# Per-group depth of the mask-column fusion (shorter for the first row group, longer for the rest) across the Vector and Tensor engine code, with a simplified condition in the Scalar phase helper

A Trainium2 kernel in raw Bass, reviewed for correctness before it was run.

## The reference

~~~python
import numpy as np
import jax
import jax.numpy as jnp
def _softmax(x, axis=-1):
    return jax.nn.softmax(x, axis=axis)
def _gelu(x):
    return jax.nn.gelu(x, approximate=True)
def _silu(x):
    return jax.nn.silu(x)
def _sigmoid(x):
    return jax.nn.sigmoid(x)
def _layernorm(x, axis=-1, eps=1e-05):
    m = jnp.mean(x, axis=axis, keepdims=True)
    v = jnp.var(x, axis=axis, keepdims=True)
    return (x - m) / jnp.sqrt(v + eps)
def _scatter_add(tgt, idx, src, axis=0):
    return tgt.at[idx].add(src)
def _segment_sum(src, seg, n):
    return jax.ops.segment_sum(src, seg, n)
kernel_name = 'mk_adj_preln_d1_adj_r2_474416'
def setup_inputs(seed: int=0):
    np.random.seed(seed)
    _w = jnp.asarray
    def _rec_inputs():
        import jax
        import jax.numpy as jnp
        _gk = jax.random.key(seed)
        x = -9.806e-05 + 1 * jax.random.normal(jax.random.fold_in(_gk, 1), (4096, 64), jnp.float32)
        _a = jax.random.bernoulli(jax.random.fold_in(_gk, 2), 0.00390625, (4096, 4096))
        _af = _a.astype(jnp.float32)
        adj = _af
        return (x, adj)
    x, adj = _rec_inputs()
    def _L0_gnn_setup():
        import jax, jax.numpy as jnp
        import numpy as np
        N, D_IN, D_OUT = (4096, 64, 64)
        MAX_NEIGH = 100
        DECAY = 0.5
        key = jax.random.key(seed)
        k1, k2, k3, k4 = jax.random.split(key, 4)
        stdv = 1.0 / np.sqrt(D_OUT)
        inputs = {'input': jax.random.normal(k1, (N, D_IN), dtype=jnp.float32), 'adj': jax.random.randint(k2, (N, N), 0, 2).astype(jnp.float32), 'weight': jax.random.uniform(k3, (D_IN, D_OUT), minval=-stdv, maxval=stdv, dtype=jnp.float32), 'bias': jax.random.uniform(k4, (D_OUT,), minval=-stdv, maxval=stdv, dtype=jnp.float32)}
        return inputs
    _L0_gnn_all = _L0_gnn_setup()
    _L0_gnn_in = {k: v for k, v in _L0_gnn_all.items() if k in ('weight', 'bias')}
    del _L0_gnn_all
    return {'x': x, 'adj': adj, 'L0_gnn_weight': _L0_gnn_in['weight'], 'L0_gnn_bias': _L0_gnn_in['bias']}
def reference(x, adj, L0_gnn_weight, L0_gnn_bias):
    import jax
    import jax.numpy as jnp
    def _L0_gnn_ref(input, adj, weight, bias):
        import jax, jax.numpy as jnp
        import numpy as np
        N, D_IN, D_OUT = (4096, 64, 64)
        MAX_NEIGH = 100
        DECAY = 0.5
        support = input @ weight
        mask = (adj != 0).astype(support.dtype)
        rank = jnp.cumsum(mask, axis=1)
        deg = rank[:, -1:]
        k = jnp.minimum(deg, float(MAX_NEIGH))
        pos = rank - (deg - k)
        w = mask * jnp.where(pos > 0, DECAY ** (k - pos), 0.0)
        out = w @ support + bias
        return out
    h = jnp.maximum(_layernorm(x, axis=-1), 0.0)
    x = x + _L0_gnn_ref(h, adj, L0_gnn_weight, L0_gnn_bias)
    return x
_drawn_inputs = setup_inputs
def setup_inputs(seed=0):
    import zlib
    import numpy as np
    out = dict(_drawn_inputs(seed))
    spreads = {}
    factors = {}
    for name, (base, spread) in spreads.items():
        noise = np.random.default_rng([zlib.crc32(name.encode()), seed]).standard_normal(out[name].shape)
        drawn = base * np.exp(spread * noise) if base else spread * noise
        out[name] = jnp.asarray(drawn.astype(out[name].dtype))
    for name, factor in factors.items():
        out[name] = (out[name] * factor).astype(out[name].dtype)
    return out
~~~

## The kernel before

This version passed the check below.

~~~python
import concourse.bass as bass
from concourse import mybir
from contextlib import ExitStack
def gnn_decay_kernel(nc, x, adj, weight, bias, out):
    fp32 = mybir.dt.float32
    bf16 = mybir.dt.bfloat16
    i16 = mybir.dt.int16
    ALU = mybir.AluOpType
    ACT = mybir.ActivationFunctionType
    AX = mybir.AxisListType
    N, D = x.shape
    P = 128
    T = N // P
    NT = N // P
    GT = 4
    NG = NT // GT
    NC = GT
    LAG = T // 2
    AHEAD = 5
    TURN = 8
    MAX_NEIGH = 100
    STEP = 128.0
    OWN = 128 * STEP
    FUSED = 6
    SCALE = 2.0 ** (127 - MAX_NEIGH)
    EPS = 1e-5
    LEVELS = T.bit_length() - 1
    RND = 4
    RT = T // RND
    ROUNDS = range(RND - 1, -1, -1)
    adj_t = adj.rearrange("(n q) j -> n q j", q=P)
    out_p = out.rearrange("(m k q) d -> m q k d", q=P, k=2)
    ctx = ExitStack()
    with ctx:
        def sb(name, shape, dt):
            return ctx.enter_context(nc.sbuf_tensor(name, shape, dt))
        def pb(name, shape, dt):
            return ctx.enter_context(nc.psum_tensor(name, shape, dt))
        def sem(name):
            return ctx.enter_context(nc.semaphore(name))
        adj_f = sb("adj_f", [P, GT, N], fp32)
        masks = sb("masks", [P, 2, GT, N], bf16)
        part_sums = [sb(f"part_sums{l}", [P, 2 * P, T >> (l + 1)], bf16) for l in range(LEVELS - 1)]
        totals = sb("totals", [P, 2, GT, P], bf16)
        totals_t = sb("totals_t", [P, 2, GT, P], bf16)
        w_t = sb("w_t", [P, NC, 2, P], bf16)
        support = sb("support", [P, T, 3, D], bf16)
        x_rows = sb("x_rows", [P, NT, D], fp32)
        xb = x_rows
        bias_b = sb("bias_b", [P, D], fp32)
        sum_a = sb("sum_a", [P, 2, D], fp32)
        sum_b = sb("sum_b", [P, 2, D], fp32)
        x_cols = sb("x_cols", [P, T, D], fp32)
        cen = sb("cen", [P, T, D], fp32)
        h = x_cols
        h_t = sb("h_t", [P, T // 2, P], fp32)
        rest = sb("rest", [P, T, D], fp32)
        sq = rest
        row_sum = sb("row_sum", [P, T], fp32)
        mean = sb("mean", [P, T], fp32)
        sq_sum = sb("sq_sum", [P, T], fp32)
        var_eps = sb("var_eps", [P, T], fp32)
        std, rough, newton_a, newton_b = (sb(n, [P, T], fp32) for n in ("std", "rough", "newton_a", "newton_b"))
        rstd = sb("rstd", [P, T], fp32)
        w2 = sb("w2", [P, P], fp32)
        ident_f = sb("ident_f", [P, P], fp32)
        ident = sb("ident", [P, P], bf16)
        diag_past = sb("diag_past", [P, P], bf16)
        behind = sb("behind", [P, P], bf16)
        ones = sb("ones", [P, P], bf16)
        offset = sb("offset", [P, P], bf16)
        chain = [pb(f"chain{c}", [P, 512], fp32) for c in range(NC)]
        acc = pb("acc", [P, 2, 2, 512], fp32)
        def support_ps(n):
            return (chain[2], chain[3], acc[:, 1, 0, :], acc[:, 1, 1, :])[n]
        x_loaded = sem("x_loaded")
        rows_loaded = sem("rows_loaded")
        weight_loaded = sem("weight_loaded")
        adj_loaded = [sem(f"adj_loaded{k}") for k in range(GT)]
        zeroed = sem("zeroed")
        w2_zeroed = sem("w2_zeroed")
        consts_ready = sem("consts_ready")
        ln_step = sem("ln_step")
        sum_ready = sem("sum_ready")
        mean_ready = sem("mean_ready")
        cen_ready = sem("cen_ready")
        sq_ready = sem("sq_ready")
        std_ready = sem("std_ready")
        h_ready = sem("h_ready")
        h_turned = sem("h_turned")
        h_t_ready = sem("h_t_ready")
        support_ps_ready = sem("support_ps_ready")
        high_ready = sem("high_ready")
        rest_ready = sem("rest_ready")
        low_ready = sem("low_ready")
        middle_ready = sem("middle_ready")
        mask_ready = sem("mask_ready")
        halved = sem("halved")
        fused = sem("fused")
        totals_ready = sem("totals_ready")
        totals_turned = sem("totals_turned")
        totals_t_ready = sem("totals_t_ready")
        chain_ready = [sem(f"chain_ready{c}") for c in range(NC)]
        w_ready = [sem(f"w_ready{c}") for c in range(NC)]
        pair_ready = sem("pair_ready")
        low_added = sem("low_added")
        middle_added = sem("middle_added")
        rows_done = sem("rows_done")
        stored = sem("stored")
        block = ctx.enter_context(nc.Block())
        @block.sync
        def _(sp):
            sp.dma_start(x_cols[:, :, :], x.rearrange("(p t) d -> p t d", t=T)).then_inc(x_loaded, 16)
            for k in range(GT):
                sp.dma_start(adj_f[:, k, :], adj_t[k]).then_inc(adj_loaded[k], 16)
            with sp.Fori(1, NG) as g:
                for k in range(GT):
                    sp.wait_ge(mask_ready, GT * g + (k + 1 - GT))
                    sp.dma_start(adj_f[:, k, :], adj_t[GT * g + k]).then_inc(adj_loaded[k], 16)
            with sp.Fori(0, 2 * NG) as q:
                sp.wait_ge(rows_done, q + 2)
                sp.dma_start(out_p[q], xb[:, bass.ds(2 * q, 2), :]).then_inc(stored, 16)
            sp.wait_ge(stored, 16 * 2 * NG)
        @block.gpsimd
        def _(pool):
            nc.gpsimd.memset(w2[:, :], 0.0).then_inc(w2_zeroed, 1)
            nc.gpsimd.memset(ident_f[:, :], 0.0).then_inc(zeroed, 1)
            nc.gpsimd.memset(ident[:, :], 0.0).then_inc(zeroed, 1)
            nc.gpsimd.memset(diag_past[:, :], 0.0).then_inc(zeroed, 1)
            nc.gpsimd.memset(behind[:, :], -STEP / OWN).then_inc(zeroed, 1)
            nc.gpsimd.memset(ones[:, :], 1.0).then_inc(consts_ready, 1)
            nc.gpsimd.memset(offset[:, :], -(OWN - MAX_NEIGH * STEP) / P).then_inc(consts_ready, 1)
            pool.wait_ge(zeroed, 4)
            for m, value in ((ident_f, 1.0), (ident, 1.0), (diag_past, -(OWN + STEP) / OWN)):
                nc.gpsimd.affine_select(out=m[:, :], in_=m[:, :], compare_op=ALU.not_equal, fill=value, base=0,
                                        pattern=[[-1, P]], channel_multiplier=1).then_inc(consts_ready, 1)
            nc.gpsimd.affine_select(out=behind[:, :], in_=behind[:, :], compare_op=ALU.is_gt, fill=0.0, base=0,
                                    pattern=[[-1, P]], channel_multiplier=1).then_inc(consts_ready, 1)
            pool.wait_ge(mean_ready, 1)
            nc.gpsimd.tensor_tensor(cen[:, :, :], x_cols[:, :, :], mean[:, :].unsqueeze(2).to_broadcast([P, T, D]),
                                    ALU.subtract).then_inc(cen_ready, 1)
            pool.wait_ge(ln_step, 7)
            pool.wait_ge(cen_ready, 1)
            for r in ROUNDS:
                ts = slice(r * RT, (r + 1) * RT)
                nc.gpsimd.tensor_tensor(h[:, ts, :], cen[:, ts, :],
                                        rstd[:, ts].unsqueeze(2).to_broadcast([P, RT, D]),
                                        ALU.mult).then_inc(h_ready, 1)
            for n, r in enumerate(ROUNDS):
                ts = slice(r * RT, (r + 1) * RT)
                if n < 2:
                    pool.wait_ge(middle_ready, n + 1)
                else:
                    pool.wait_ge(rest_ready, n + 1)
                    nc.gpsimd.tensor_copy(support[:, ts, 1, :], rest[:, ts, :]).then_inc(middle_ready, 1)
                    pool.wait_ge(middle_ready, n + 1)
                nc.gpsimd.tensor_tensor(support[:, ts, 2, :], rest[:, ts, :], support[:, ts, 1, :],
                                        ALU.subtract).then_inc(low_ready, 1)
            pool.wait_ge(rows_loaded, 32)
            nc.gpsimd.tensor_tensor(xb[:, :, :], x_rows[:, :, :],
                                    bias_b[:, :].unsqueeze(1).to_broadcast([P, NT, D]),
                                    ALU.add).then_inc(rows_done, 1)
        @block.scalar
        def _(act):
            act.wait_ge(w2_zeroed, 1)
            act.dma_start(w2[0:D, 0:D], weight).then_inc(weight_loaded, 16)
            act.dma_start(w2[D:2 * D, D:2 * D], weight).then_inc(weight_loaded, 16)
            act.dma_start(bias_b[:, :], bias.rearrange("(a d) -> a d", a=1).to_broadcast([P, D]))\
               .then_inc(rows_loaded, 16)
            act.wait_ge(cen_ready, 1)
            nc.scalar.activation(sq[:, :, :], cen[:, :, :], ACT.Square).then_inc(sq_ready, 1)
            act.wait_ge(ln_step, 2)
            nc.scalar.activation(std[:, :], var_eps[:, :], ACT.Sqrt).then_inc(std_ready, 1)
            def turn_h(n):
                r = ROUNDS[n]
                act.wait_ge(h_turned, n + 1)
                nc.scalar.activation(h_t[:, 4 * r:4 * r + 4, :],
                                     acc[:, 1, n % 2, :].rearrange("p (a b) -> p a b", a=4),
                                     ACT.Relu).then_inc(h_t_ready, 1)
            def high_part(n):
                r = ROUNDS[n]
                act.wait_ge(support_ps_ready, n + 1)
                nc.scalar.activation(support[:, r * RT:(r + 1) * RT, 0, :],
                                     support_ps(n).rearrange("p (t d) -> p t d", d=D),
                                     ACT.Copy, scale=SCALE).then_inc(high_ready, 1)
            def middle_part(n):
                ts = slice(ROUNDS[n] * RT, (ROUNDS[n] + 1) * RT)
                act.wait_ge(rest_ready, n + 1)
                nc.scalar.activation(support[:, ts, 1, :], rest[:, ts, :], ACT.Copy).then_inc(middle_ready, 1)
            for n in range(RND + 1):
                if n < RND:
                    turn_h(n)
                if n:
                    high_part(n - 1)
                if n == RND - 1:
                    act.dma_start(x_rows[:, :, :], x.rearrange("(n q) d -> q n d", q=P)).then_inc(rows_loaded, 16)
            def turn_out(v, i):
                b, p = i // 2 % 2, i % 2
                act.wait_ge(totals_turned, 4 * v + (i + 1))
                nc.scalar.activation(totals_t[:, b, 2 * p:2 * p + 2, :],
                                     acc[:, b, p, 6 * D:6 * D + P].bitcast(bf16).rearrange("p (k i) -> p k i", k=2),
                                     ACT.Copy).then_inc(totals_t_ready, 1)
            def weigh(c, n, slot):
                act.wait_ge(chain_ready[c], n + 1)
                nc.scalar.activation(w_t[:, c, slot, :].bitcast(i16), chain[c][:, :P],
                                     ACT.Relu).then_inc(w_ready[c], 1)
            def phase(v, i, first, last):
                for n in range(LAG):
                    if n == LAG - AHEAD + 1 and not isinstance(v, int) or (
                            n == LAG - AHEAD + 1 and isinstance(v, int) and i + 1 < 2 * NG):
                        turn_out(v, i + 1)
                    for c in range(NC):
                        m = LAG * (i - c // 2) + n
                        if not (first and c >= 2) and not (last and c < 2):
                            weigh(c, 4 * LAG * v + m, m % 2)
            turn_out(0, 0)
            middle_part(0)
            middle_part(1)
            phase(0, 0, True, False)
            for i in (1, 2, 3):
                phase(0, i, False, False)
            with act.Fori(0, NG // 2 - 2) as v:
                for i in (4, 5, 6, 7):
                    phase(v, i, False, False)
            for i in range(2 * NG - 4, 2 * NG + 1):
                phase(0, i, False, i == 2 * NG)
        @block.vector
        def _(dve):
            dve.wait_ge(x_loaded, 16)
            nc.vector.reduce_sum(row_sum[:, :], x_cols[:, :, :], AX.X).then_inc(sum_ready, 1)
            dve.wait_ge(sum_ready, 1)
            nc.vector.tensor_scalar(mean[:, :], row_sum[:, :], 1.0 / D, None, ALU.mult).then_inc(mean_ready, 1)
            def mask(v, i, h2):
                b, k, g = i // 2 % 2, i % 2 * 2 + h2, i // 2
                dve.wait_ge(adj_loaded[k], 32 * v + 16 * (g + 1))
                if g >= 2:
                    dve.wait_ge(chain_ready[k], 2 * T * v + T * (g - 1))
                nc.vector.tensor_scalar(masks[:, b, k, :], adj_f[:, k, :], 0.0, OWN,
                                        ALU.not_equal, ALU.mult).then_inc(mask_ready, 1)
            def tiles(i):
                b, p = i // 2 % 2, i % 2
                return masks[:, b, 2 * p:2 * p + 2, :].rearrange("q k (p t) -> q (k p) t", t=T)
            def halve(v, i, l):
                b, p = i // 2 % 2, i % 2
                half = T >> (l + 1)
                if l:
                    dve.wait_ge(halved, 4 * (LEVELS - 1) * v + ((LEVELS - 1) * i + l))
                    src = part_sums[l - 1]
                else:
                    dve.wait_ge(mask_ready, 8 * v + 2 * (i + 1))
                    src = tiles(i)
                if half > 1:
                    nc.vector.tensor_tensor(part_sums[l][:, :, :], src[:, :, 0:half], src[:, :, half:2 * half],
                                            ALU.add).then_inc(halved, 1)
                else:
                    nc.vector.tensor_tensor(totals[:, b, 2 * p:2 * p + 2, :].rearrange("q k p -> q (k p)"),
                                            src[:, :, 0], src[:, :, 1], ALU.add).then_inc(totals_ready, 1)
            def fuse(i):
                m = tiles(i)
                nc.vector.scalar_tensor_tensor(out=m[:, :, 0:FUSED], in0=m[:, :, 1:FUSED + 1],
                                               scalar=-(OWN + STEP) / OWN, in1=m[:, :, 0:FUSED], op0=ALU.mult,
                                               op1=ALU.add).then_inc(fused, 1)
            def combine(v, i, part):
                b, p = i // 2 % 2, i % 2
                ps = acc[:, b, p, 0:6 * D].rearrange("q (k s d) -> q k s d", k=2, s=3)
                rows = xb[:, bass.ds(8 * v + 2 * i, 2), :]
                if part == 0:
                    dve.wait_ge(pair_ready, 4 * v + (i + 1))
                    nc.vector.tensor_tensor(sum_a[:, :, :], ps[:, :, 2, :], rows, ALU.add).then_inc(low_added, 1)
                if part == 1:
                    dve.wait_ge(low_added, 4 * v + (i + 1))
                    nc.vector.tensor_tensor(sum_b[:, :, :], ps[:, :, 1, :], sum_a[:, :, :],
                                            ALU.add).then_inc(middle_added, 1)
                if part == 2:
                    dve.wait_ge(middle_added, 4 * v + (i + 1))
                    nc.vector.tensor_tensor(rows, ps[:, :, 0, :], sum_b[:, :, :], ALU.add).then_inc(rows_done, 1)
            def rest_part(n):
                ts = slice(ROUNDS[n] * RT, (ROUNDS[n] + 1) * RT)
                dve.wait_ge(high_ready, n + 1)
                nc.vector.scalar_tensor_tensor(
                    out=rest[:, ts, :], in0=support_ps(n).rearrange("p (t d) -> p t d", d=D), scalar=SCALE,
                    in1=support[:, ts, 0, :], op0=ALU.mult, op1=ALU.subtract).then_inc(rest_ready, 1)
            def rstd_rows():
                dve.wait_ge(sq_ready, 1)
                nc.vector.reduce_sum(sq_sum[:, :], sq[:, :, :], AX.X).then_inc(ln_step, 1)
                dve.wait_ge(ln_step, 1)
                nc.vector.tensor_scalar(var_eps[:, :], sq_sum[:, :], 1.0 / D, EPS, ALU.mult, ALU.add)\
                    .then_inc(ln_step, 1)
                dve.wait_ge(std_ready, 1)
                nc.vector.reciprocal(rough[:, :], std[:, :]).then_inc(ln_step, 1)
                dve.wait_ge(ln_step, 3)
                nc.vector.tensor_tensor(newton_a[:, :], rough[:, :], rough[:, :], ALU.mult).then_inc(ln_step, 1)
                dve.wait_ge(ln_step, 4)
                nc.vector.tensor_tensor(newton_b[:, :], newton_a[:, :], var_eps[:, :], ALU.mult).then_inc(ln_step, 1)
                dve.wait_ge(ln_step, 5)
                nc.vector.tensor_scalar(newton_a[:, :], newton_b[:, :], -0.5, 1.5, ALU.mult, ALU.add)\
                    .then_inc(ln_step, 1)
                dve.wait_ge(ln_step, 6)
                nc.vector.tensor_tensor(rstd[:, :], newton_a[:, :], rough[:, :], ALU.mult).then_inc(ln_step, 1)
            mask(0, 0, 0)
            rstd_rows()
            mask(0, 0, 1)
            for l in range(LEVELS):
                halve(0, 0, l)
            rest_part(0)
            rest_part(1)
            def pair(v, i):
                mask(v, i, 0)
                mask(v, i, 1)
                for l in range(LEVELS):
                    halve(v, i, l)
                    if i >= 4 and l == 1:
                        fuse(i)
                    if i >= 4 and 1 <= l <= 3:
                        combine(v, i - 4, l - 1)
            pair(0, 1)
            rest_part(2)
            rest_part(3)
            fuse(0)
            fuse(1)
            for i in (2, 3):
                pair(0, i)
                fuse(i)
            dve.wait_ge(rows_done, 1)
            with dve.Fori(0, NG // 2 - 1) as v:
                for i in (4, 5, 6, 7):
                    pair(v, i)
            for i in range(4):
                for part in range(3):
                    combine(NG // 2 - 1, i, part)
        @block.tensor
        def _(pe):
            pe.wait_ge(consts_ready, 5)
            def turn_h(n):
                pe.wait_ge(h_ready, n + 1)
                if n >= 2:
                    pe.wait_ge(h_t_ready, n - 1)
                for q in range(4):
                    t = ROUNDS[n] * RT + 2 * q
                    last = nc.tensor.transpose(acc[:, 1, n % 2, q * P:(q + 1) * P],
                                               h[:, t:t + 2, :].rearrange("p t d -> p (t d)"), ident_f[:, :])
                last.then_inc(h_turned, 1)
            def make_support(n):
                pe.wait_ge(h_t_ready, n + 1)
                for q in range(4):
                    last = nc.tensor.matmul(support_ps(n)[:, q * P:(q + 1) * P], h_t[:, 4 * ROUNDS[n] + q, :],
                                            w2[:, :], start=True, stop=True)
                last.then_inc(support_ps_ready, 1)
            pe.wait_ge(weight_loaded, 32)
            for n in range(RND + 1):
                if n < RND:
                    turn_h(n)
                if n:
                    make_support(n - 1)
            def turn_totals(u, j, p):
                q = 2 * j + p
                pe.wait_ge(totals_ready, 4 * u + (q + 1))
                if q >= 3:
                    pe.wait_ge(rows_done, 4 * u + (q - 2))
                for k in (2 * p, 2 * p + 1):
                    at = 6 * D + k % 2 * P // 2
                    last = nc.tensor.transpose(acc[:, j % 2, p, at:at + P // 2].bitcast(bf16), totals[:, j % 2, k, :],
                                               ident[:, :])
                last.then_inc(totals_turned, 1)
            def columns(b, c, s):
                return masks[:, b, c, :].rearrange("q (p t) -> q p t", t=T)[:, :, T - 1 - s]
            def count(u, j, c, s):
                b = j % 2
                if s == 0:
                    pe.wait_ge(totals_t_ready, 4 * u + (2 * j + c // 2 + 1))
                if not (isinstance(u, int) and u == 0 and j == 0 and s == 0):
                    pe.wait_ge(w_ready[c], 2 * T * u + (T * j + s))
                if s == T - FUSED:
                    pe.wait_ge(fused, 4 * u + (2 * j + c // 2 + 1))
                if s == 0:
                    nc.tensor.matmul(chain[c][:, :P], behind[:, :], totals_t[:, b, c, :],
                                     start=True, stop=False, skip_group_check=True)
                    nc.tensor.matmul(chain[c][:, :P], offset[:, :], ones[:, :],
                                     start=False, stop=False, skip_group_check=True)
                elif s < T - FUSED:
                    nc.tensor.matmul(chain[c][:, :P], columns(b, c, s - 1), diag_past[:, :],
                                     start=False, stop=False, skip_group_check=True)
                nc.tensor.matmul(chain[c][:, :P], columns(b, c, s), ident[:, :],
                                 start=False, stop=True, skip_group_check=True).then_inc(chain_ready[c], 1)
            def product(b, c, s):
                at = c % 2 * 3 * D
                mm = nc.tensor.matmul(acc[:, b, c // 2, at:at + 3 * D], w_t[:, c, s % 2, :],
                                      support[:, T - 1 - s, :, :].rearrange("p s d -> p (s d)"),
                                      start=(s == 0 and c % 2 == 0), stop=(s == T - 1), skip_group_check=True)
                if s == T - 1 and c % 2:
                    mm.then_inc(pair_ready, 1)
            def beat(u, j, c, s, first):
                count(u, j, c, s)
                if s:
                    if first and c < 2 and (s - 1) % RT == 0:
                        pe.wait_ge(low_ready, (s - 1) // RT + 1)
                    product(j % 2, c, s - 1)
                elif not first:
                    product(1 - j % 2, c, T - 1)
            def group(u, j, first, after):
                for s in range(T):
                    if s == LAG - AHEAD:
                        turn_totals(u, j, 1)
                    if s == T - AHEAD and after:
                        turn_totals(u, j + 1, 0)
                    for c in (0, 1):
                        beat(u, j, c, s, first)
                    for c in (2, 3):
                        if s >= LAG:
                            beat(u, j, c, s - LAG, first)
                        elif not first:
                            beat(u, j - 1, c, s + T - LAG, False)
            turn_totals(0, 0, 0)
            group(0, 0, True, True)
            with pe.Fori(0, NG // 2 - 1) as u:
                for j in (1, 2):
                    group(u, j, False, True)
            group(0, NG - 1, False, False)
            for c in (0, 1):
                pe.wait_ge(w_ready[c], NG * T)
                product(1, c, T - 1)
            for s in range(T - LAG, T):
                for c in (2, 3):
                    beat(0, NG - 1, c, s, False)
            for c in (2, 3):
                pe.wait_ge(w_ready[c], NG * T)
                product(1, c, T - 1)
_INS = ["x", "adj", "L0_gnn_weight", "L0_gnn_bias"]
def kernel(**inputs):
    import numpy as np
    import concourse.bacc as bacc
    from concourse import mybir as mb
    from concourse.bass_utils import run_bass_kernel_spmd
    nc = bacc.Bacc("TRN2", target_bir_lowering=False, num_devices=1)
    arrays, args = {}, []
    for name in _INS:
        a = np.ascontiguousarray(inputs[name])
        arrays[f"in_{name}"] = a
        args.append(nc.dram_tensor(f"in_{name}", a.shape, mb.dt.from_np(a.dtype), kind="ExternalInput").ap())
    shape = inputs["x"].shape
    args.append(nc.dram_tensor("out_0", shape, mb.dt.float32, kind="ExternalOutput").ap())
    gnn_decay_kernel(nc, *args)
    r = run_bass_kernel_spmd(nc, [arrays], core_ids=[0])
    return r.results[0]["out_0"]
~~~

## The change

The running count in PSUM normally takes two matmuls per step: one removes the previous mask column and one adds the current column. Vector can precompute the combined column for the last steps of a group, which saves the `diag_past` matmul there. The change replaces the single depth of 6 with `FUSED = (4, 8)`: a short depth for the first group, whose fusion comes late in the prologue, and 8 for every later group. It also drops the unused `TURN` and shortens an equivalent condition in `phase`.

~~~diff
--- before.py
+++ after.py
@@ -16,13 +16,12 @@
     NG = NT // GT
     NC = GT
     LAG = T // 2
     AHEAD = 5
-    TURN = 8
     MAX_NEIGH = 100
     STEP = 128.0
     OWN = 128 * STEP
-    FUSED = 6
+    FUSED = (4, 8)
     SCALE = 2.0 ** (127 - MAX_NEIGH)
     EPS = 1e-5
     LEVELS = T.bit_length() - 1
     RND = 4
@@ -205,10 +204,9 @@
                 nc.scalar.activation(w_t[:, c, slot, :].bitcast(i16), chain[c][:, :P],
                                      ACT.Relu).then_inc(w_ready[c], 1)
             def phase(v, i, first, last):
                 for n in range(LAG):
-                    if n == LAG - AHEAD + 1 and not isinstance(v, int) or (
-                            n == LAG - AHEAD + 1 and isinstance(v, int) and i + 1 < 2 * NG):
+                    if n == LAG - AHEAD + 1 and i + 1 < 2 * NG:
                         turn_out(v, i + 1)
                     for c in range(NC):
                         m = LAG * (i - c // 2) + n
                         if not (first and c >= 2) and not (last and c < 2):
@@ -254,12 +252,12 @@
                                             ALU.add).then_inc(halved, 1)
                 else:
                     nc.vector.tensor_tensor(totals[:, b, 2 * p:2 * p + 2, :].rearrange("q k p -> q (k p)"),
                                             src[:, :, 0], src[:, :, 1], ALU.add).then_inc(totals_ready, 1)
-            def fuse(i):
+            def fuse(i, steps):
                 m = tiles(i)
-                nc.vector.scalar_tensor_tensor(out=m[:, :, 0:FUSED], in0=m[:, :, 1:FUSED + 1],
-                                               scalar=-(OWN + STEP) / OWN, in1=m[:, :, 0:FUSED], op0=ALU.mult,
+                nc.vector.scalar_tensor_tensor(out=m[:, :, 0:steps], in0=m[:, :, 1:steps + 1],
+                                               scalar=-(OWN + STEP) / OWN, in1=m[:, :, 0:steps], op0=ALU.mult,
                                                op1=ALU.add).then_inc(fused, 1)
             def combine(v, i, part):
                 b, p = i // 2 % 2, i % 2
                 ps = acc[:, b, p, 0:6 * D].rearrange("q (k s d) -> q k s d", k=2, s=3)
@@ -309,19 +307,19 @@
                 mask(v, i, 1)
                 for l in range(LEVELS):
                     halve(v, i, l)
                     if i >= 4 and l == 1:
-                        fuse(i)
+                        fuse(i, FUSED[1])
                     if i >= 4 and 1 <= l <= 3:
                         combine(v, i - 4, l - 1)
             pair(0, 1)
             rest_part(2)
             rest_part(3)
-            fuse(0)
-            fuse(1)
+            fuse(0, FUSED[0])
+            fuse(1, FUSED[0])
             for i in (2, 3):
                 pair(0, i)
-                fuse(i)
+                fuse(i, FUSED[1])
             dve.wait_ge(rows_done, 1)
             with dve.Fori(0, NG // 2 - 1) as v:
                 for i in (4, 5, 6, 7):
                     pair(v, i)
@@ -365,20 +363,21 @@
             def columns(b, c, s):
                 return masks[:, b, c, :].rearrange("q (p t) -> q p t", t=T)[:, :, T - 1 - s]
             def count(u, j, c, s):
                 b = j % 2
+                steps = FUSED[not (isinstance(u, int) and u == 0 and j == 0)]
                 if s == 0:
                     pe.wait_ge(totals_t_ready, 4 * u + (2 * j + c // 2 + 1))
                 if not (isinstance(u, int) and u == 0 and j == 0 and s == 0):
                     pe.wait_ge(w_ready[c], 2 * T * u + (T * j + s))
-                if s == T - FUSED:
+                if s == T - steps:
                     pe.wait_ge(fused, 4 * u + (2 * j + c // 2 + 1))
                 if s == 0:
                     nc.tensor.matmul(chain[c][:, :P], behind[:, :], totals_t[:, b, c, :],
                                      start=True, stop=False, skip_group_check=True)
                     nc.tensor.matmul(chain[c][:, :P], offset[:, :], ones[:, :],
                                      start=False, stop=False, skip_group_check=True)
-                elif s < T - FUSED:
+                elif s < T - steps:
                     nc.tensor.matmul(chain[c][:, :P], columns(b, c, s - 1), diag_past[:, :],
                                      start=False, stop=False, skip_group_check=True)
                 nc.tensor.matmul(chain[c][:, :P], columns(b, c, s), ident[:, :],
                                  start=False, stop=True, skip_group_check=True).then_inc(chain_ready[c], 1)
~~~

## The check

The check is the build for the chip, then a run in the instruction-level simulator with its race detector on. The run must end, and the outputs must be finite and agree with the reference within bounds. The ways it can end:

A. it passes
B. a data race: two accesses to the same memory (SBUF, PSUM or DRAM) that nothing orders, a PSUM bank conflict among them
C. a semaphore race: a wait that different increments can meet, or an increment or clear that is not ordered with a wait and can change what the wait sees
D. deadlock or hang: instructions wait on each other for ever, whether the build finds the cycle, the simulator stops, or the run times out
E. NaN or inf turns up in an output or on the way
F. wrong values: finite, but they differ from the reference by more than the check allows
G. a read of memory that was never written or still holds another tile's data, or an access out of bounds
H. the build refuses the kernel: no space, an operand or instruction that the hardware rules do not allow, or a check of the builder such as low-precision accumulation
I. the chip stops the program with an error

## The review, before the run

**Least trusted place: which depth each side picks for group 0, chains 2 and 3.**

The writer is Vector. `fuse(0, FUSED[0])` and `fuse(1, FUSED[0])` fuse 4 columns. Pair 1 is `masks[:, 0, 2:4, :]`, so chains 2 and 3 of group 0 have only columns 0..3 fused.

The reader is `count`, which picks `steps = FUSED[not (isinstance(u, int) and u == 0 and j == 0)]` while the program is built. Chains 2 and 3 run `LAG` = 16 steps late. `group(0, 0, True, True)` issues only their s = 0..15. Their s = 16..31 come from `beat(u, j - 1, c, s + T - LAG, False)` inside `with pe.Fori(0, NG // 2 - 1) as u`, at j = 1.

There `u` is a loop register, so `isinstance` is false and `steps` is 8. On trip 0 this is group 0, whose masks were fused for 4. On trips 1 and 2 it is groups 2 and 4, fused for 8 by `fuse(i, FUSED[1])`, and those agree.

**Consequence in numbers.**
- At s = 24..27 the `elif s < T - steps` matmul is skipped, yet columns 7..4 are raw. The term `-(OWN + STEP)` for a set bit in column 8, 7, 6 or 5 is never added.
- Column 4 is still removed, through fused column 3.
- After an unremoved bit, the chain stays at (100 - cnt)·128 instead of going negative, where cnt is the number of later neighbours. Every lower column in that partition then gets weight 2^-cnt without an edge.
- With density 1/256, about 128·4/256 = 2 such bits fall in each of rows 256..511. Those rows are plainly wrong.

**Finite or not.**
- A second set bit below the first adds OWN again, giving 16384 + (100 - cnt)·128, at most 29184. This fits int16 and reads as bf16 2^(101-cnt).
- Against support scaled by 2^27, the product is 2^(128-cnt)·support. It overflows fp32 when cnt = 0 and |support| ≥ 1.
- There are 26 column pairs, so 32768·26/65536 gives about 13 events.
- In about 3 of them the second bit is also never removed, and 6 to 8 columns pile up. Those overflow for cnt of 0 or 1, and often for 2.
- The other 10 or so add one column each. Support has a spread near 0.41 over 64 features, so they overflow in roughly half of the cnt = 0 cases.
- Each cnt has a chance near 1/16. About 0.9 overflows are expected, a chance of 55 to 60 percent of at least one inf. Otherwise the outputs are finite but absurdly large.

**Checked and safe.**
- Chains 0 and 1 of group 0 use an integer `u` with j = 0, so 4 matches 4. The last group has u = 0 and j = 7, so 8 matches `fuse` in the Vector loop. Groups 1 to 6 use 8 on both sides for chains 0 and 1. Chains 2 and 3 also match in every group after 0.
- Counts of `fused`: two prologue calls, two in `for i in (2, 3)`, and four per trip for three trips make 16. The waits `4 * u + (2 * j + c // 2 + 1)` reach at most 16, and the increments arrive in pair order.
- Write against PE read: `s == T - steps` waits before the first column below `steps`. In the mismatched case the wait comes early, at s = 24, and asks for 2, which `fuse(1)` supplies. No unordered access and no cycle arises.
- `fuse` against `halve`: `halve` at l = 1 waits for level 0, and `fuse` follows it. Later mask writes still wait for `chain_ready`.
- In-place overlap: out column t is read only at t and t - 1, in ascending order. The Trainium skill page "VectorE: DVE Perf Modes" gives two-tensor ops no two-port mode. The pattern passed at depth 6.
- Fused values are 16384, -16512, -128 and 0, all exact in bf16.
- `phase`: Scalar loop indices are 4..7, so `i + 1 < 16` is always true and the rewrite is equivalent.
- No shape, bank or allocation changes.

Chances: A 1%, B 1%, C 1%, D 1%, E 50%, F 44%, G 1%, H 1%, I 0%.

Forecast: E

## The result

The version produced NaN or inf.

~~~text
NonfiniteError: unnamed has 10 nonfinite elements, 0.04069010416666667%
~~~

## The repair

A later version passed the same check. Against the failing version:

~~~diff
--- before.py
+++ after.py
@@ -315,7 +315,7 @@
             rest_part(2)
             rest_part(3)
             fuse(0, FUSED[0])
-            fuse(1, FUSED[0])
+            fuse(1, FUSED[1])
             for i in (2, 3):
                 pair(0, i)
                 fuse(i, FUSED[1])
@@ -364,7 +364,7 @@
                 return masks[:, b, c, :].rearrange("q (p t) -> q p t", t=T)[:, :, T - 1 - s]
             def count(u, j, c, s):
                 b = j % 2
-                steps = FUSED[not (isinstance(u, int) and u == 0 and j == 0)]
+                steps = FUSED[not (isinstance(u, int) and u == 0 and j == 0 and c < 2)]
                 if s == 0:
                     pe.wait_ge(totals_t_ready, 4 * u + (2 * j + c // 2 + 1))
                 if not (isinstance(u, int) and u == 0 and j == 0 and s == 0):
~~~

## Which parts matter

Each of these was run through the same check:

- only the part of the repair at lines 318 to 318 (from `fuse(1, FUSED[0])`) of the failing version: passed the check
- only the part of the repair at lines 367 to 367 (from `steps = FUSED[not (isinstance(u, int) and u == 0 and j == 0)]`) of the failing version: produced NaN or inf, as before

## Why

**The fault.** Vector and Tensor disagree on how many columns of one buffer are fused. The buffer is `masks[:, 0, 2:4, :]`, which holds chains 2 and 3 of group 0.

Vector fuses it by `fuse(1, FUSED[0])`, that is columns 0 to 3. Tensor takes its depth from `steps = FUSED[not (isinstance(u, int) and u == 0 and j == 0)]`, which is evaluated while the program is built.

Chains 2 and 3 run `LAG` = 16 steps late. `group(0, 0, True, True)` issues only their s = 0 to 15. Their s = 16 to 31 come from `beat(u, j - 1, c, s + T - LAG, False)` with j = 1 inside the `pe.Fori` loop. There `u` is not an `int`, so `steps` is 8. On the first trip that code serves group 0, whose masks are fused for 4.

**The arithmetic.** With `steps` 8, the `diag_past` matmul is left out from s = 24. At s = 24, 25, 26 and 27 it would have removed columns 8, 7, 6 and 5. Columns 7 to 4 are still raw, so nothing else removes those bits. Column 4 is removed, through fused column 3.

A set bit that is not removed leaves the chain at (100 - cnt)·128, where cnt counts the later neighbours. A second set bit below it adds `OWN` = 16384 and gives at most 29184. Relu passes that as an int16, and as bf16 bits it reads 2^(101-cnt). Support carries the factor 2^27, so the product is 2^(128-cnt)·support, which overflows fp32 for cnt = 0 and |support| of about 1 or more.

The message fits this. Ten elements at 0.04069010416666667% means 24576 elements in all, which is 128 × 192, the `[P, 3 * D]` output of `product`.

**The repair.** The runs of parts decide. `fuse(1, FUSED[1])` alone passes. It fuses columns 0 to 7 of that buffer, which is what the loop's code already expects. The wait at s = 24 asks `fused` for 2, and this call supplies the second increment. This is a cure, because every step after the first again either removes the previous column by `diag_past` or reads a fused column.

The added `and c < 2` alone still fails. It alters `steps` only for integer `u` = 0, j = 0 and c of 2 or 3, and there s goes only to 15. Neither T - 4 = 28 nor T - 8 = 24 is reached, so by reading, the same matmuls and waits are issued. It only makes the expression state the true rule.

The removal of `TURN` and the shorter condition in `phase` have nothing to do with it; the repair keeps both.

**Not settled.** The message does not say which product overflowed, or whether the ten elements lie in one row. With the review's spread of 0.41, one column at cnt = 0 would overflow about one feature in 64. Ten therefore suggest several columns piling up or several rows, but no run shows it.

## On a chip

Yes, by reading; not run on a chip. The skipped matmuls are missing from the program itself, so the chip would compute the same wrong weights, and the Trainium skill page "TensorE: Matmul & The Clock Gate" says accumulation into PSUM is fp32, so inf or huge values would appear in rows 256 to 511. This rests on the code and that page; nothing shown suggests that the chip would stop.

## The review in hindsight

The review was right in place, cause and letter. The deciding step was to ask where the lagging chains of group 0 are issued: "Their s = 16..31 come from `beat(u, j - 1, c, s + T - LAG, False)` inside `with pe.Fori(0, NG // 2 - 1) as u`, at j = 1." From there `isinstance(u, int)` is false, and 8 against 4 follows.

It then carried the missing removal through to the bf16 exponent and found that a second set bit reaches 2^128·support. That made inf a real possibility beside finite wrong values. The choice between the two letters was close, 50 against 44, and rested on an estimate over the random adjacency: about 0.9 overflows expected. Reading without the drawn adjacency does not decide it, and the review gave it only as a chance.

It also closed the `fused` counts and the early wait at s = 24 correctly, which spoke against a race or a hang at `fused`.

## What to carry to other kernels

When a constant shared by a producer and a consumer on different engines becomes a per-group choice, list for every buffer the value that each side uses, including parts of one group that are issued from another group's loop. A test such as `isinstance(u, int)` is decided at build time, so it cannot make a loop body treat its first trip differently; work that lags into a loop must match the loop's setting. Matching semaphore counts prove nothing about the contents: here the waits were satisfied and the data still had the wrong form. Where integers are reinterpreted as float bits, a missing correction can become an overflow.
